# A change to a kernel

A Trainium2 kernel in raw Bass. Each change is traced through the code before it is run; then its result is given, and at the end why.

## The inputs

From the reference program:

~~~python
kernel_name = 'mk_xattn_ffn_d1_seqx_r4_4895b5'
~~~

The reference program's inputs, by name, type and shape:

~~~text
x: float32 [16, 112, 512]
ctx_2048: float32 [16, 375, 512]
mask_1xSxS2_ff0: float32 [1, 112, 375]
L0_xattn_Wq: float32 [512, 2048]
L0_xattn_bq: float32 [2048]
L0_xattn_Wk: float32 [512, 512]
L0_xattn_bk: float32 [512]
L0_xattn_Wv: float32 [512, 512]
L0_xattn_bv: float32 [512]
L0_xattn_Wo: float32 [2048, 512]
L0_xattn_qn_w: float32 [128]
L0_xattn_kn_w: float32 [128]
L0_ffn_router_w: float32 [512, 8]
L0_ffn_gate_w: float32 [8, 512, 512]
L0_ffn_up_w: float32 [8, 512, 512]
L0_ffn_down_w: float32 [8, 512, 512]
L0_ffn_shared_gate_w: float32 [512, 512]
L0_ffn_shared_up_w: float32 [512, 512]
L0_ffn_shared_down_w: float32 [512, 512]
~~~

## The kernel

This version passes the check below. Parts that the changes do not touch are left out, as marked.

~~~python
from contextlib import ExitStack
import numpy as np
import concourse.bass as bass
from concourse import mybir
F32 = mybir.dt.float32
F32R = mybir.dt.float32r
BF16 = mybir.dt.bfloat16
I32 = mybir.dt.int32
U32 = mybir.dt.uint32
ALU = mybir.AluOpType
ACT = mybir.ActivationFunctionType
AX_X = mybir.AxisListType.X
B, S, H = 16, 112, 512
SE = 375
NH, NKV, HD = 16, 4, 128
G = NH // NKV
KC = H // 128
# ... lines 18 to 21 left out
TOK = B * S
NT = TOK // 128
F = 512
FC = F // 128
E = 8
SLOTS = (TOK - E) // 128 + E
# ... lines 28 to 36 left out
def wait(eng, sem, value):
    if not isinstance(value, int) or value > 0:
        eng.wait_ge(sem, value)
def wait_apart(eng, passed, sem, value):
    eng.wait_ge(sem, value)
    eng.sem_inc(passed, 1)
def xattn_ffn_kernel(nc, x, ctxT, mask, wq, bq_rows, wk, bk_rows, wv, bv_cols, qn_col, kn_col, wo,
                     router, expert_w, shared_w, out):
    with ExitStack() as outer:
        def sb(name, shape, dt=F32, into=outer):
            return into.enter_context(nc.sbuf_tensor(name, shape, dt))
        def psum(name, shape, dt=F32):
            return outer.enter_context(nc.psum_tensor(name, shape, dt))
        def sem(name):
            return outer.enter_context(nc.semaphore(name))
# ... lines 52 to 57 stand in the diff
        a_small.close()
        router_sb = sb("router_sb", [128, KC, E])
        below = sb("below", [128, 128], BF16)
        ones = sb("ones", [128, 128], BF16)
        iota_e = sb("iota_e", [128, NT, E])
        slot_row = sb("slot_row", [128, SLOTS])
        chosen_b = sb("chosen_b", [128, NT, E], BF16)
        seen_b = sb("seen_b", [128, NT + 1, E], BF16)
        logits = sb("logits", [128, NT, E])
        best = sb("best", [128, NT])
        spare = sb("spare", [128, NT, E])
        lowest_at = sb("lowest_at", [128, NT])
        count_i = sb("count_i", [128, 3, E], I32)
        padded = sb("padded", [128, E])
        start = sb("start", [128, E + 1])
        place = sb("place", [128, NT])
        place_i = sb("place_i", [128, NT], I32)
        place_now = [sb(f"place_now{i}", [128, 1], I32) for i in range(2)]
        owner = sb("owner", [128, 2, SLOTS])
        owner_i = sb("owner_i", [128, SLOTS], I32)
        held_i = sb("held_i", [128, SLOTS], I32)
# ... lines 79 to 90 stand in the diff
        gathered = sb("gathered", [128, NT, H], F32, d_phase)
        base = sb("base", [128, NT, H], F32, d_phase)
        d_phase.close()
        wq_part = [sb(f"wq_{n}", [128, KC, NH * HD], F32R) for n in ("hi", "lo")]
        wide_part = wq_part
        a_phase = ExitStack()
        def a_sb(name, shape, dt=F32):
            return sb(name, shape, dt, a_phase)
        wk_part = [a_sb(f"wk_{n}", [128, KC, NKV * HD], F32R) for n in ("hi", "lo")]
        wv_part = [a_sb(f"wv_{n}", [128, KC, NKV * HD], F32R) for n in ("hi", "lo")]
        ctx_raw = a_sb("ctx_raw", [128, KC, SE])
        ctx_part = [a_sb(f"ctx_{n}", [128, KC, SE], F32R) for n in ("hi", "lo")]
        x_sb = a_sb("x_sb", [S, H])
# ... lines 104 to 120 left out
        a_phase.close()
        b_phase = ExitStack()
        b1_early = ExitStack()
        wo_stage = [sb(f"wo_stage{i}", [128, PIECE], F32, b1_early) for i in range(4)]
        at_raw = sb("at_raw", [128, NH, 128], F32, b1_early)
        at_part = [[sb(f"at_{n}{p}", [128, NH, 128], F32R, b1_early) for n in ("hi", "lo")] for p in range(2)]
        b1_early.close()
        sb("before_experts", [128, HELD_FIRST * 3 * KC * F - 2 * KC * NH * HD], F32, b_phase)
        sb("first_expert", [128, 3, KC, F], F32, b_phase)
        shared_raw = [sb(f"shared_raw{i}", [128, PIECE], F32, b_phase) for i in range(3)]
# ... lines 131 to 137 stand in the diff
        hT_f = sb("hT_f", [128, KC, 128], F32, b1_phase)
        b1_phase.close()
        b2_phase = ExitStack()
        h_in = [sb(f"h_in{p}", [128, H], F32, b2_phase) for p in range(2)]
        hT_part = [sb(f"hT_{n}", [128, KC, 128], F32R, b2_phase) for n in ("hi", "lo")]
        xs_out = [sb(f"xs_out{p}", [128, H], F32, b2_phase) for p in range(2)]
        mT_part = [sb(f"mT_{n}", [128, FC, 128], F32R, b2_phase) for n in ("hi", "lo")]
        mid_sb = sb("mid_sb", [128, F], F32, b2_phase)
        gate_sb = sb("gate_sb", [128, F], F32, b2_phase)
        b2_phase.close()
        b_phase.close()
        attended = nc.dram_tensor("attended", [128, NH, TOK], F32, kind="Internal").ap()
        h_dram = nc.dram_tensor("h_rows", [TOK, H], F32, kind="Internal").ap()
        xs_dram = nc.dram_tensor("xs_rows", [SLOTS * 128, H], F32, kind="Internal").ap()
        x2_dram = nc.dram_tensor("x2_rows", [TOK, H], F32, kind="Internal").ap()
        y_dram = nc.dram_tensor("y_rows", [SLOTS * 128, H], F32, kind="Internal").ap()
# ... lines 154 to 161 left out
        turn_ps = psum("turn_ps", [128, 512])
        pT_ps = [psum(f"pT_ps{i}", [128, 512]) for i in range(2)]
        o_ps = psum("o_ps", [128, 512])
        stage_loaded = [sem(f"stage_loaded{i}") for i in range(2)]
        consts_loaded, mask_loaded, ctx_loaded, x_loaded, o_stored = (
            sem(n) for n in ("consts_loaded", "mask_loaded", "ctx_loaded", "x_loaded", "o_stored"))
        w_hi, w_lo, made = sem("w_hi"), sem("w_lo"), sem("made")
        key_padded = sem("key_padded")
        ident_zeroed, ident_made, qws_made = sem("ident_zeroed"), sem("ident_made"), sem("qws_made")
        ctx_hi, ctx_lo = sem("ctx_hi"), sem("ctx_lo")
        ln_stats, ln_step, ln_rsqrt, x_normed, x_turned, xT_hi, xT_lo = (
            sem(n) for n in ("ln_stats", "ln_step", "ln_rsqrt", "x_normed", "x_turned", "xT_hi", "xT_lo"))
        q_proj, q_biased, q_squared, q_mean, q_rsqrt, q_normed, q_turned, qT_hi, qT_lo = (
            sem(n) for n in ("q_proj", "q_biased", "q_squared", "q_mean", "q_rsqrt", "q_normed", "q_turned", "qT_hi", "qT_lo"))
        k_proj, k_biased, k_squared, k_mean, k_rsqrt, k_normed, k_turned, kT_hi, kT_lo = (
            sem(n) for n in ("k_proj", "k_biased", "k_squared", "k_mean", "k_rsqrt", "k_normed", "k_turned", "kT_hi", "kT_lo"))
        v_proj, v_hi, v_lo = sem("v_proj"), sem("v_hi"), sem("v_lo")
        scored, masked, negated, exped, inverted, p_normed, p_turned, pT_hi, pT_lo, pv_done, o_made = (
            sem(n) for n in ("scored", "masked", "negated", "exped", "inverted", "p_normed", "p_turned",
                             "pT_hi", "pT_lo", "pv_done", "o_made"))
        b_consts, wo_hi, wo_lo, at_loaded, at_hi, at_lo, xin_loaded, projected, x_added = (
            sem(n) for n in ("b_consts", "wo_hi", "wo_lo", "at_loaded", "at_hi", "at_lo", "xin_loaded", "projected", "x_added"))
        wo_loaded = [sem(f"wo_loaded{i}") for i in range(4)]
        b_step, b_var, b_rsqrt, h_made, h_turned, hT_copied, routed, best_found, ranked = (
            sem(n) for n in ("b_step", "b_var", "b_rsqrt", "h_made", "h_turned", "hT_copied", "routed",
                             "best_found", "ranked"))
        tables, score_made, counted, plan, placed, owners, zeroed, rows_zeroed, shared_hi, shared_lo = (
            sem(n) for n in ("tables", "score_made", "counted", "plan", "placed", "owners", "zeroed", "rows_zeroed",
                             "shared_hi", "shared_lo"))
        h2_turned, hT_hi, hT_lo, gated, upped, silued, mid_made, mid_turned, mT_hi, mT_lo, shared_out, shared_added = (
            sem(n) for n in ("h2_turned", "hT_hi", "hT_lo", "gated", "upped", "silued", "mid_made", "mid_turned",
                             "mT_hi", "mT_lo", "shared_out", "shared_added"))
        xs_made = sem("xs_made")
        e_turned, eT_hi, eT_lo, e_silued, e_mid, e_mid_turned, emT_hi, emT_lo, y_made, chunk_hi, chunk_lo, chunk_used, act_passed = (
            sem(n) for n in ("e_turned", "eT_hi", "eT_lo", "e_silued", "e_mid", "e_mid_turned", "emT_hi", "emT_lo", "y_made",
# ... lines 197 to 203 stand in the diff
        shared_loaded = [sem(f"shared_loaded{i}") for i in range(3)]
        x2_stored, out_stored, experts_held, chosen_made = (
            sem(n) for n in ("x2_stored", "out_stored", "experts_held", "chosen_made"))
        dve_passed, pool_passed = sem("dve_passed"), sem("pool_passed")
        acc_made = sem("acc_made")
        now_copied, final_made = sem("now_copied"), sem("final_made")
        pieces = [(wk_part, None, wk), (wv_part, None, wv)] + [(wq_part, c, wq) for c in range(KC)]
        K_PIECE, V_PIECE, Q_PIECE = 1, 2, len(pieces)
        PIECES_BEFORE = {0: (0, 1), 1: (2, 3), 2: (4, 5)}
        V_TILE = {0: 0, 1: 1, 3: 2}
# ... lines 214 to 225 left out
        def run(eng, slot, tail):
# ... lines 227 to 231 left out
            with eng.Fori(1, B // 2 - 1) as pair:
# ... lines 233 to 235 left out
            for b in range(B - 2, B):
                for g in range(NKV):
                    slot(b, b % 2, g, True, b < B - 1)
# ... lines 239 to 248 left out
        def through(i, p, each=16):
            return (each // 2) * (i - p) + each
# ... lines 251 to 254 left out
        def rows(t, i):
            return t[bass.ds(i * 128, 128), :]
        def wo_high(act, pieces_now):
            act.wait_ge(q_proj, 4 * B)
            for c in pieces_now:
                act.wait_ge(wo_loaded[c], 16)
                nc.scalar.copy(wide_part[0][:, c, :], wo_stage[c][:]).then_inc(wo_hi, 1)
        def wo_low(dve, pieces_now):
            for c in pieces_now:
                dve.wait_ge(wo_hi, c + 1)
                nc.vector.tensor_tensor(wide_part[1][:, c, :], wo_stage[c][:], wide_part[0][:, c, :].bitcast(F32),
                                        ALU.subtract).then_inc(wo_lo, 1)
        def load_at(sp, i):
            sp.wait_ge(at_lo, i)
            sp.dma_start(at_raw[:], attended[:, :, bass.ds(i * 128, 128)]).then_inc(at_loaded, 16)
        def chunks_through(j, k):
            if isinstance(j, int) and j == 0:
                return k + 1
            if isinstance(j, int) and j == SLOTS:
# ... lines 274 to 279 left out
        GATE, UP, DOWN = range(KC), range(KC, 2 * KC), range(2 * KC, 3 * KC)
        def chunk_high(act, j, held, chunks):
            for k in chunks:
                before = chunks_through(j, k) - RING
                if not isinstance(before, int) or before > 0:
                    wait_apart(act, act_passed, chunk_used, before)
                nc.scalar.copy(chunk_part[k % RING][0][:], chunk_of(held, k)).then_inc(chunk_hi, 1)
        def chunk_low(dve, j, held, chunks):
            for k in chunks:
                dve.wait_ge(chunk_hi, chunks_through(j, k))
# ... lines 290 to 303 stand in the diff
                sp.dma_start(x_in[:], rows(x.rearrange("b s h -> (b s) h"), i)).then_inc(xin_loaded, 16)
                if not first:
                    store_h(i - 1, 1 - p)
            def store_h(i, p):
                sp.wait_ge(h_made, i + 1)
                sp.dma_start(rows(h_dram, i), h_out[p][:]).then_inc(h_stored[p], 16)
            steps(sp, NT, load_tile)
            sp.wait_ge(at_lo, NT)
            sp.wait_ge(projected, NT - 1)
            for n in range(3):
                sp.dma_start(shared_raw[n][:].rearrange("p (c n) -> p c n", c=KC),
                             shared_w[n].rearrange("(c p) n -> p c n", p=128)).then_inc(shared_loaded[n], 16)
            sp.wait_ge(rows_zeroed, 16)
            sp.wait_ge(h_stored[0], 8 * NT)
            sp.dma_start(h_in[0][:], rows(h_dram, 0)).then_inc(h_loaded[0], 16)
            store_h(NT - 1, (NT - 1) % 2)
            sp.wait_ge(h_stored[1], 8 * NT)
            def store_x2(i):
                sp.wait_ge(shared_added, i + 1)
                sp.dma_start(rows(x2_dram, i), layer(acc, i)).then_inc(x2_stored, 16)
            def load_h(i, p, first, last):
                if not first:
                    wait(sp, h2_turned, i - 1)
                    wait(sp, xs_made, i - 1)
                if not first:
                    sp.dma_start(h_in[p][:], rows(h_dram, i)).then_inc(h_loaded[p], 16)
                if not (isinstance(i, int) and i < 2):
                    store_x2(i - 2)
            steps(sp, NT, load_h)
            for i in range(NT - 2, NT):
# ... lines 334 to 344 stand in the diff
                sp.wait_ge(y_made, j + 2)
                sp.dma_start(rows(y_dram, j), y_out[:]).then_inc(y_stored, 16)
            steps(sp, SLOTS, block)
            store_y(SLOTS - 1)
            sp.wait_ge(y_made, SLOTS + 1)
            sp.wait_ge(x2_stored, 16 * NT)
            for i in range(0, NT, GATHERS):
                end = min(NT, i + GATHERS)
                sp.dma_start(base[:, i:end, :], x2_dram.rearrange("(t p) n -> p t n", p=128)[:, i:end, :]).then_inc(base_loaded[i // GATHERS], 16)
            for i in range(NT):
                sp.wait_ge(final_made, i + 1)
                sp.dma_start(rows(out.rearrange("b s h -> (b s) h"), i), gathered[:, i, :]).then_inc(out_stored, 16)
            sp.wait_ge(out_stored, 16 * NT)
# ... lines 358 to 365 stand in the diff
            def rsqrt(i, p, first, last):
                pool.wait_ge(b_var, i + 1)
                nc.gpsimd.tensor_tensor(ln_rs128, ln_var128, minus_half[:, 0:1], ALU.pow).then_inc(b_rsqrt, 1)
            steps(pool, NT, rsqrt)
            pool.wait_ge(placed, 1)
            pool.wait_ge(rows_zeroed, 16)
            def scatter(i, p, first, last):
                wait_apart(pool, pool_passed, xs_made, i + 1)
                nc.gpsimd.indirect_dma_start(out=xs_dram[:, :], out_offset=bass.IndirectOffsetOnAxis(ap=place_now[p][:, 0:1], axis=0),
                                             in_=xs_out[p][:], in_offset=None).then_inc(xs_stored[p], 16)
# ... lines 376 to 379 left out
            pool.wait_ge(x2_stored, 16 * NT)
# ... lines 381 to 383 left out
            for e in range(EARLY, E):
                if e == HELD:
                    wait_apart(pool, pool_passed, y_made, pool.value_load(count_i[0:1, 1, 0:1], min_val=0, max_val=NT) + 1)
                for n in range(3):
                    load_expert(pool, e, [n])
                    pool.wait_ge(expert_loaded[e], 16 * (n + 1))
                pool.sem_inc(experts_held, 1)
            pool.wait_ge(y_made, SLOTS + 1)
            pool.wait_ge(y_stored, 16 * SLOTS)
            for i in range(NT):
# ... lines 394 to 400 stand in the diff
            nc.gpsimd.iota(iota_e[:], pattern=[[0, NT], [1, E]], base=0, channel_multiplier=0, allow_small_or_imprecise_dtypes=True).then_inc(tables, 1)
            nc.gpsimd.iota(slot_row[:], pattern=[[128, SLOTS]], base=0, channel_multiplier=0, allow_small_or_imprecise_dtypes=True).then_inc(tables, 1)
            pool.wait_ge(tables, 5)
            nc.gpsimd.affine_select(out=below[:], in_=below[:], compare_op=ALU.is_gt, fill=0.0, base=0,
                                    pattern=[[1, 128]], channel_multiplier=-1).then_inc(tables, 1)
        def later_act(act):
            def high(i, p):
                if isinstance(i, int) and i == 1:
                    act.wait_ge(o_made, 4 * B)
                act.wait_ge(at_loaded, 16 * (i + 1))
                nc.scalar.copy(at_part[p][0][:], at_raw[:]).then_inc(at_hi, 1)
# ... lines 412 to 417 left out
            def copy_hT(i):
                if isinstance(i, int) and i == 0:
                    act.wait_ge(o_stored, 16 * 4 * B)
                act.wait_ge(h_turned, i + 1)
                nc.scalar.copy(hT_f[:].rearrange("p c n -> p (c n)"), turn_ps[:]).then_inc(hT_copied, 1)
            steps(act, NT, tile)
            def shared_high(n):
                act.wait_ge(shared_loaded[n], 16)
                act.wait_ge(projected, NT)
                nc.scalar.copy(wide_part[0][:, n, :], shared_raw[n][:]).then_inc(shared_hi, 1)
# ... lines 428 to 431 left out
            def hT_high(i):
                act.wait_ge(h2_turned, i + 1)
                nc.scalar.copy(hT_part[0][:].rearrange("p c n -> p (c n)"), turn_ps[:]).then_inc(hT_hi, 1)
            hT_high(0)
            act.wait_ge(shared_lo, 3)
            for e in range(1, EARLY):
                load_expert(act, e)
            def shared(i, p, first, last):
                act.wait_ge(gated, i + 1)
                wait(act, mid_made, i)
                nc.scalar.activation(gate_sb[:], score_ps[0][:], ACT.Silu).then_inc(silued, 1)
                if isinstance(i, int) and i == 1:
                    act.wait_ge(best_found, 1)
                    nc.scalar.activation(score[:], best[:], ACT.Sigmoid).then_inc(score_made, 1)
                if not last:
                    hT_high(i + 1)
                act.wait_ge(mid_turned, i + 1)
                nc.scalar.copy(mT_part[0][:].rearrange("p c n -> p (c n)"), pT_ps[0][:]).then_inc(mT_hi, 1)
            steps(act, NT, shared)
# ... lines 451 to 457 stand in the diff
                act.wait_ge(experts_held, owner_now + 1)
                chunk_high(act, j, held, GATE)
            def block_high(j):
                act.wait_ge(e_turned, j + 1)
                nc.scalar.copy(eT_part[0][:].rearrange("p c n -> p (c n)"), turn_ps[:]).then_inc(eT_hi, 1)
            def out_y(j):
                if isinstance(j, int) and j == SLOTS - 1:
                    act.wait_ge(chunk_used, 3 * KC * SLOTS)
                else:
                    act.wait_ge(chunk_used, chunks_through(j + 1, 3 * KC - 1))
                wait(act, y_stored, 16 * j)
# ... lines 469 to 474 stand in the diff
                wait(act, e_mid_turned, j)
                nc.scalar.activation(emid_sb[:], score_ps[0][:], ACT.Silu).then_inc(e_silued, 1)
                if not first:
                    chunk_high(act, j, place_of_slot(act, j - 1), DOWN)
                if not last:
                    block_high(j + 1)
                    gate_high(j + 1)
                act.wait_ge(e_mid_turned, j + 1)
                nc.scalar.copy(emT_part[0][:].rearrange("p c n -> p (c n)"), pT_ps[0][:]).then_inc(emT_hi, 1)
                if not first:
                    out_y(j - 1)
            steps(act, SLOTS, block)
            chunk_high(act, SLOTS, place_of_slot(act, SLOTS - 1), DOWN)
            out_y(SLOTS - 1)
        def later_dve(dve):
            def low(i, p):
                dve.wait_ge(at_hi, i + 1)
                nc.vector.tensor_tensor(at_part[p][1][:], at_raw[:], at_part[p][0][:].bitcast(F32), ALU.subtract).then_inc(at_lo, 1)
            def tile(i, p, first, last):
# ... lines 494 to 505 left out
                if not first:
                    wait(dve, h_stored[p], through(i - 2, p))
# ... lines 508 to 511 left out
            def hT_low(i):
                dve.wait_ge(hT_hi, i + 1)
                nc.vector.tensor_tensor(hT_part[1][:].rearrange("p c n -> p (c n)"), turn_ps[:],
# ... lines 515 to 549 left out
            def scale(i, p):
                dve.wait_ge(placed, 1)
                dve.wait_ge(h_loaded[p], through(i, p))
                if not (isinstance(i, int) and i < 2):
                    dve.wait_ge(xs_stored[p], through(i - 2, p))
# ... lines 555 to 558 left out
            def block_low(j):
                dve.wait_ge(eT_hi, j + 1)
                nc.vector.tensor_tensor(eT_part[1][:].rearrange("p c n -> p (c n)"), turn_ps[:],
# ... lines 562 to 564 left out
            def block(j, p, first, last):
# ... lines 566 to 570 left out
                nc.vector.tensor_tensor(emid_sb[:], score_ps[1][:], emid_sb[:], ALU.mult).then_inc(e_mid, 1)
# ... lines 572 to 579 left out
            steps(dve, SLOTS, block)
            chunk_low(dve, SLOTS, place_of_slot(dve, SLOTS - 1), DOWN)
# ... lines 582 to 586 left out
        def done(dve, ins):
            step_no[0] += 1
            ins.then_inc(plan, 1)
            dve.wait_ge(plan, step_no[0])
        def over_experts(t):
            return t.rearrange("p (t a) -> p t a", a=1).broadcast_to([128, NT, E])
        def over_tiles(t):
            return t.rearrange("p (a e) -> p a e", a=1).broadcast_to([128, NT, E])
# ... lines 595 to 633 left out
        def later_pe(pe):
# ... lines 635 to 645 left out
            def project(p, heads):
                for h in heads:
                    ins = products(pe, score_ps[p][:], [a[:, h, :] for a in at_part[p]],
                                   [w[:, h // 4, (h % 4) * H:(h % 4 + 1) * H] for w in wide_part], h == 0, h == NH - 1)
                if NH - 1 in heads:
                    ins.then_inc(projected, 1)
            def turn(i, p):
                pe.wait_ge(h_made, i + 1)
                wait(pe, hT_copied, i)
                for c in range(KC):
                    ins = nc.tensor.transpose(turn_ps[:, c * 128:(c + 1) * 128], h_out[p][:, c * 128:(c + 1) * 128], ident[:])
                ins.then_inc(h_turned, 1)
            def route(i):
# ... lines 659 to 661 left out
                for c in range(KC):
                    ins = nc.tensor.matmul(k_ps[:, bass.ds(i * E, E)], hT_f[:, c, :], router_sb[:, c, :], start=(c == 0), stop=(c == KC - 1))
                ins.then_inc(routed, 1)
# ... lines 665 to 672 left out
            def turn_h(i, p):
                pe.wait_ge(h_loaded[p], through(i, p))
                wait(pe, hT_lo, i)
                for c in range(KC):
                    ins = nc.tensor.transpose(turn_ps[:, c * 128:(c + 1) * 128], h_in[p][:, c * 128:(c + 1) * 128], ident[:])
                ins.then_inc(h2_turned, 1)
# ... lines 679 to 681 left out
            def shared_down(i):
# ... lines 683 to 686 left out
                for c in range(FC):
                    ins = products(pe, o_ps[:], [m[:, c, :] for m in mT_part], [w[:, c, :] for w in weights(2)], c == 0, c == FC - 1)
                ins.then_inc(shared_out, 1)
            def shared(i, p, first, last):
                pe.wait_ge(hT_lo, i + 1)
                wait(pe, mid_made, i)
                for n, done in ((0, gated), (1, upped)):
                    if isinstance(i, int) and i == 0:
                        pe.wait_ge(shared_lo, n + 1)
                    for c in range(KC):
                        ins = products(pe, score_ps[n][:], [t[:, c, :] for t in hT_part], [w[:, c, :] for w in weights(n)],
                                       c == 0, c == KC - 1)
                    ins.then_inc(done, 1)
                if isinstance(i, int) and i == 1:
                    rank()
                    shared_down(0)
                if not last:
                    turn_h(i + 1, 1 - p)
                if not (isinstance(i, int) and i < 2):
                    shared_down(i - 1)
                pe.wait_ge(mid_made, i + 1)
                wait(pe, mT_lo, i)
                for c in range(FC):
                    ins = nc.tensor.transpose(pT_ps[0][:, c * 128:(c + 1) * 128], mid_sb[:, c * 128:(c + 1) * 128], ident[:])
# ... lines 711 to 721 stand in the diff
                    pe.wait_ge(chunk_lo, chunks_through(j, k))
                    c = k % KC
                    products(pe, out, [t[:, c, :] for t in rows_part], [w[:] for w in chunk_part[k % RING]], c == 0, c == KC - 1).then_inc(chunk_used, 1)
            def down(j, step):
                pe.wait_ge(emT_lo, j + 1)
                if isinstance(j, int) and j == 0:
# ... lines 728 to 741 stand in the diff
                wait(pe, emT_lo, j)
                for c in range(FC):
                    ins = nc.tensor.transpose(pT_ps[0][:, c * 128:(c + 1) * 128], emid_sb[:, c * 128:(c + 1) * 128], ident[:])
                ins.then_inc(e_mid_turned, 1)
            steps(pe, SLOTS, block)
            down(SLOTS - 1, SLOTS)
        block = outer.enter_context(nc.Block())
        @block.sync
        def _(sp):
            sp.dma_start(ctx_raw[:], ctxT[0]).then_inc(ctx_loaded, 16)
# ... lines 752 to 761 left out
            def store(b, g, s):
                sp.wait_ge(o_made, s + 1)
                sp.dma_start(attended[:, g * G:(g + 1) * G, bass.ds(b * S, S)],
                             o_sb[:].rearrange("p (h n) -> p h n", h=G)).then_inc(o_stored, 16)
            def load(dst, src, b, to):
                at = src[b] if isinstance(b, int) else src[bass.ds(b, 1)].rearrange(
                    "a p n -> (a p) n" if len(src.shape) == 3 else "a p c n -> p (a c) n")
                sp.dma_start(dst, at).then_inc(to, 16)
            def slot(b, p, g, attend, ahead):
                s = 4 * b + g
                if attend and not (isinstance(s, int) and s == 0):
                    store(b if g else b - 1, (g - 1) % NKV, s - 1)
                if g == 3:
                    if not isinstance(b, int) or b + 2 < B:
                        sp.wait_ge(x_turned, b + 2)
                        load(x_sb[:], x, b + 2, x_loaded)
# ... lines 778 to 791 stand in the diff
                store(B - 1, NKV - 1, 4 * B - 1)
                sp.wait_ge(o_stored, 16 * 4 * B)
            run(sp, slot, tail)
            later_sp(sp)
# ... lines 796 to 801 stand in the diff
            nc.gpsimd.memset(ident[:], 0.0).then_inc(ident_zeroed, 1)
            pool.wait_ge(ident_zeroed, 1)
            nc.gpsimd.affine_select(out=ident[:], in_=ident[:], compare_op=ALU.not_equal, fill=1.0, base=0,
                                    pattern=[[-1, 128]], channel_multiplier=1).then_inc(ident_made, 1)
            pool.wait_ge(made, 1)
            def split_ctx(c):
                pool.wait_ge(ctx_hi, c + 1)
                nc.gpsimd.tensor_tensor(ctx_part[1][:], ctx_raw[:], ctx_part[0][:].bitcast(F32), ALU.subtract).then_inc(ctx_lo, 1)
            split_ctx(0)
            def slot(b, p, g, attend, ahead):
# ... lines 812 to 815 left out
                if ahead and g < 3:
# ... lines 817 to 819 left out
                    nc.gpsimd.tensor_tensor(k_sb[:].rearrange("p (h n) -> p h n", h=NKV), k_sb[:].rearrange("p (h n) -> p h n", h=NKV),
                                            k_rs.rearrange("p (h a) -> p h a", a=1).broadcast_to([TK, NKV, HD]), ALU.mult).then_inc(k_normed, 1)
# ... lines 822 to 824 left out
                if g == 3 and (not isinstance(b, int) or b + 2 < B):
# ... lines 826 to 829 left out
        def _(act):
            def weights_high(which):
                for j in which:
                    act.wait_ge(stage_loaded[j % 2], 16 * (j // 2 + 1))
                    nc.scalar.copy(piece_part(j, 0), stage[j % 2][:]).then_inc(w_hi, 1)
            weights_high(PIECES_BEFORE[0])
            def square(source, sums, rows, done, count, other, other_count):
                wait(act, done, count - 1)
                wait(act, other, other_count)
                for h in range(G):
                    at = slice(h * HD, (h + 1) * HD)
                    last = nc.scalar.activation(squares[0:rows, at], source[:, at], ACT.Square, accum_out=sums[:, h:h + 1])
                last.then_inc(done, 1)
            def slot(b, p, g, attend, ahead):
# ... lines 844 to 849 left out
                if next_q:
                    act.wait_ge(q_biased, s1 + 1)
                    square(q_sb, q_ss, S, q_squared, s1 + 1, k_squared, 3 * b1 + g * ahead)
                if ahead and g == 2:
                    act.wait_ge(x_turned, b1 + 1)
                    nc.scalar.copy(xT_part[0][:].rearrange("p c n -> p (c n)"), turn_ps[:, 0:KC * S]).then_inc(xT_hi, 1)
                if ahead and g > 0:
                    n = 3 * b1 + g
                    act.wait_ge(k_turned, n)
                    at = slice((g - 1) * TK, g * TK)
                    nc.scalar.activation(kT_part[1 - p][0][:, :, at], turn_ps[:, 0:NKV * TK].rearrange("p (h n) -> p h n", h=NKV),
                                         ACT.Copy, scale=kw_sb[:, 0:1]).then_inc(kT_hi, 1)
                if isinstance(b, int) and b == B - 1 and g >= 2:
                    wo_high(act, ((0,), (2,))[g - 2])
                if attend:
                    act.wait_ge(negated, s + 1)
                    for h in range(G):
                        nc.scalar.activation(probs[:, h, :], probs[:, h, :], ACT.Exp, bias=neg_top[:, h:h + 1],
# ... lines 868 to 873 stand in the diff
                if g == 0:
                    attended(attend, s, g)
                if ahead and g in V_TILE:
                    t = V_TILE[g]
                    act.wait_ge(v_proj, 3 * b1 + t + 1)
                    nc.scalar.copy(v_part[1 - p][0][:, t, :], k_ps[0:TK, :]).then_inc(v_hi, 1)
                if g > 0:
                    attended(attend, s, g)
                if next_q:
                    act.wait_ge(q_turned, s1 + 1)
                    nc.scalar.activation(qT_part[0][:], turn_ps[:, 0:G * S], ACT.Copy, scale=qws[:, 0:1]).then_inc(qT_hi, 1)
                if attend:
                    high_p(s, g, range(KT - 1))
            def high_p(s, g, tiles):
                for t in tiles:
                    act.wait_ge(p_turned, 3 * s + t + 1)
                    nc.scalar.copy(pT_part[0][:, t, :], pT_ps[(3 * g + t) % 2][0:TK, 0:G * S]).then_inc(pT_hi, 1)
            def attended(attend, s, g):
                if attend and not (isinstance(s, int) and s == 0):
                    out_of(s - 1, (g - 1) % NKV)
            def out_of(s, g):
                act.wait_ge(pv_done, s + 1)
                wait(act, o_stored, 16 * s)
# ... lines 897 to 904 stand in the diff
            later_act(act)
        @block.vector
        def _(dve):
            def split_ctx(c):
                dve.wait_ge(ctx_loaded, 16 * (c + 1))
                wait(dve, v_proj, 3 * c)
                nc.vector.tensor_copy(ctx_part[0][:], ctx_raw[:]).then_inc(ctx_hi, 1)
            split_ctx(0)
            def weights_low(which):
# ... lines 914 to 921 left out
            def scaled(rows, scales, done):
                for h in range(G):
                    at = slice(h * HD, (h + 1) * HD)
                    last = nc.vector.tensor_scalar(rows[:, at], rows[:, at], scales[:, h:h + 1], None, ALU.mult)
                last.then_inc(done, 1)
            def slot(b, p, g, attend, ahead):
# ... lines 928 to 931 left out
                if next_q:
                    dve.wait_ge(q_proj, s1 + 1)
                    gq = (g + 1) % NKV
                    nc.vector.tensor_tensor(q_sb[:], qv_ps[0:S, :], bq_sb[:, gq * G * HD:(gq + 1) * G * HD], ALU.add).then_inc(q_biased, 1)
                if attend and not (isinstance(s, int) and s == 0):
                    low_p(s - 1, (g - 1) % NKV, [KT - 1])
                for h in range(G):
                    if h == 2 and ahead and g == 2:
                        dve.wait_ge(xT_hi, b1 + 1)
                        nc.vector.tensor_tensor(xT_part[1][:].rearrange("p c n -> p (c n)"), turn_ps[:, 0:KC * S],
# ... lines 942 to 949 left out
                if ahead and g > 0:
# ... lines 951 to 953 left out
                    nc.vector.scalar_tensor_tensor(out=kT_part[1 - p][1][:, :, at], in0=turn_ps[:, 0:NKV * TK].rearrange("p (h n) -> p h n", h=NKV),
# ... lines 955 to 959 left out
                if g == 3 and (not isinstance(b, int) or b + 2 < B):
                    split_ctx(b + 2)
                if isinstance(b, int) and b == B - 1 and g >= 2:
                    wo_low(dve, (g - 2,))
# ... lines 964 to 968 left out
                        return
                    two = slice(2 * half, 2 * half + 2)
                    dve.wait_ge(exped, 4 * s + 2 * half + 2)
                    nc.vector.reciprocal(inv_total[:, two], total[:, two]).then_inc(inverted, 1)
                    dve.wait_ge(inverted, 2 * s + half + 1)
                    for h in (2 * half, 2 * half + 1):
                        nc.vector.tensor_scalar(probs[:, h, :], probs[:, h, :], inv_total[:, h:h + 1], None, ALU.mult).then_inc(p_normed, 1)
                weigh(0)
                if next_q:
# ... lines 978 to 983 stand in the diff
                if ahead and g == 0:
                    dve.wait_ge(x_loaded, 16 * (b1 + 1))
                    nc.vector.bn_stats(bn, x_sb[:]).then_inc(ln_step, 1)
                    wait_apart(dve, dve_passed, ln_step, 2 * b1 + 1)
                    nc.vector.bn_aggr(mv, bn).then_inc(ln_step, 1)
                    dve.wait_ge(ln_step, 2 * b1 + 2)
                    nc.vector.tensor_scalar(ln_var, mv[:, 1:2], LN_EPS, None, ALU.add).then_inc(ln_stats, 1)
                if ahead and g in V_TILE:
                    t = V_TILE[g]
# ... lines 993 to 998 left out
                if next_q:
                    dve.wait_ge(qT_hi, s1 + 1)
                    nc.vector.scalar_tensor_tensor(out=qT_part[1][:], in0=turn_ps[:, 0:G * S], scalar=qws[:, 0:1],
                                                   in1=qT_part[0][:].bitcast(F32), op0=ALU.mult, op1=ALU.subtract).then_inc(qT_lo, 1)
                if attend:
                    low_p(s, g, range(KT - 1))
            def low_p(s, g, tiles):
                for t in tiles:
                    dve.wait_ge(pT_hi, 3 * s + t + 1)
                    nc.vector.tensor_tensor(pT_part[1][:, t, :], pT_ps[(3 * g + t) % 2][0:TK, 0:G * S],
                                            pT_part[0][:, t, :].bitcast(F32), ALU.subtract).then_inc(pT_lo, 1)
            def tail():
# ... lines 1011 to 1017 stand in the diff
        def _(pe):
            pe.wait_ge(ident_made, 1)
            pe.wait_ge(key_padded, 4)
            def pv(b, s, g, p):
                pe.wait_ge(pT_lo, 3 * s + 3)
                pe.wait_ge(v_lo, 3 * b + 3)
                wait(pe, o_made, s)
                for t in range(KT):
                    v = [v_part[p][i][:, t, g * HD:(g + 1) * HD] for i in range(2)]
                    pT = [pT_part[i][:, t, :] for i in range(2)]
                    last = products(pe, o_ps[:, 0:G * S], v, pT, t == 0, t == KT - 1)
                last.then_inc(pv_done, 1)
            def turn_p(s, g, tiles):
                for t in tiles:
                    wait(pe, pT_lo, 3 * s + t - 1)
                    for h in range(G):
                        last = nc.tensor.transpose(pT_ps[(3 * g + t) % 2][0:TK, h * S:(h + 1) * S],
                                                   probs[:, h, t * TK:(t + 1) * TK], ident[0:S, 0:S])
                    last.then_inc(p_turned, 1)
            def project_q(b, g, b1, s1, chunks):
                if 0 in chunks:
                    pe.wait_ge(xT_lo, b1 + 1 if g == 3 else b + 1)
                    wait(pe, q_biased, s1)
# ... lines 1041 to 1048 left out
            def turn_x(b1, s):
# ... lines 1050 to 1052 left out
                for c in range(KC):
                    last = nc.tensor.transpose(turn_ps[:, c * S:(c + 1) * S], x_sb[:, c * 128:(c + 1) * 128], ident[0:S, 0:S])
# ... lines 1055 to 1078 left out
            def slot(b, p, g, attend, ahead):
# ... lines 1080 to 1089 left out
                for h in range(G):
# ... lines 1091 to 1098 left out
                    if h == 2 and ahead and g > 0:
# ... lines 1100 to 1103 left out
                        for hk in range(NKV):
                            last = nc.tensor.transpose(turn_ps[:, hk * TK:(hk + 1) * TK], k_sb[:, hk * HD:(hk + 1) * HD], ident[0:TK, 0:TK])
# ... lines 1106 to 1114 left out
                if ahead and g in (2, 3):
                    wait(pe, q_biased, s1 + 1)
                    pe.wait_ge(xT_lo, b1 + 1)
                    project_q(b if g == 2 else b1, (g + 1) % NKV, b1 if g == 2 else b1 + 1, s1 + 1, range(KC // 2))
                if next_q:
# ... lines 1120 to 1122 left out
                    for h in range(G):
                        last = nc.tensor.transpose(turn_ps[:, h * S:(h + 1) * S], q_sb[:, h * HD:(h + 1) * HD], ident[0:S, 0:S])
# ... lines 1125 to 1128 left out
            def tail():
                turn_p(4 * B - 1, NKV - 1, [KT - 1])
                pv(B - 1, 4 * B - 1, NKV - 1, 1)
            run(pe, slot, tail)
            later_pe(pe)
def kernel(x, ctx_2048, mask_1xSxS2_ff0, L0_xattn_Wq, L0_xattn_bq, L0_xattn_Wk, L0_xattn_bk, L0_xattn_Wv, L0_xattn_bv,
# ... lines 1135 to 1139 left out
    laid = {
        "x": np.asarray(x),
        "ctxT": ctx.reshape(B, SE, KC, 128).transpose(0, 3, 2, 1),
        "mask": np.asarray(mask_1xSxS2_ff0)[0],
        "wq": np.asarray(L0_xattn_Wq),
        "bq_rows": np.broadcast_to(np.asarray(L0_xattn_bq), (S, NH * HD)),
        "wk": np.asarray(L0_xattn_Wk),
        "bk_rows": np.broadcast_to(np.asarray(L0_xattn_bk), (TK, NKV * HD)),
# ... lines 1148 to 1163 left out
    out = nc.dram_tensor("out", (B, S, H), F32, kind="ExternalOutput").ap()
# ... lines 1165 to 1168 left out
~~~

## The check

Each version is built for the chip and then run in the instruction-level simulator with its race detector on. The run must end, and the outputs must be finite and agree with the reference within bounds. A version can fail by a data race, a semaphore race, a deadlock, NaN or inf, wrong values, a read of memory that it has not written, or a refusal by the build. The simulator fills memory that was never written with NaN and refuses most reads of bytes that still belong to an earlier tile. The race detector takes semaphore waits and drains, with what follows from them, as order. Queue order serves between TensorE's matmuls and transposes, except in the row-tile case below; on another engine it does not order a compute instruction's write after an earlier compute instruction's read, whatever the distance. It also counts as data races, when nothing orders them, two engines on one PSUM bank and 32-partition quadrant, reads included; two matmuls from different row tiles of one tiling mode into one bank and quadrant; and two Pool instructions in which different Q7 cores both read or both write the same 16 partitions, the cores being counted from each operand's start partition. A wait on an engine's compute instruction covers its earlier compute instructions. Most reads of SBUF or PSUM bytes last written under another tensor's name are refused, padding included.

## Change 1, to the kernel above

~~~diff
--- before.py
+++ after.py
@@ -52,6 +52,7 @@
         small = sb("small", [128, 64])
         ident = sb("ident", [128, 128])
         minus_half = sb("minus_half", [128, 4])
+        zeros = sb("zeros", [128, 128])
         a_small = ExitStack()
         bk_sb = sb("bk_sb", [TK, NKV * HD], F32, a_small)
         squares = sb("squares", [128, G * HD], BF16, a_small)
@@ -79,12 +80,11 @@
         score = sb("score", [128, NT])
         c_phase = ExitStack()
         expert_sb = sb("expert_sb", [128, HELD, 3, KC, F], F32, c_phase)
-        sb("still_base", [128, 2 * H], F32, c_phase)
-        block_in = sb("block_in", [128, H], F32, c_phase)
+        y_out = sb("y_out", [128, H], F32, c_phase)
+        emid_sb = sb("emid_sb", [128, F], F32, c_phase)
+        block_in = [sb(f"block_in{p}", [128, H], F32, c_phase) for p in range(2)]
         eT_part = [sb(f"eT_{n}", [128, KC, 128], F32R, c_phase) for n in ("hi", "lo")]
-        emid_sb = sb("emid_sb", [128, F], F32, c_phase)
         emT_part = [sb(f"emT_{n}", [128, FC, 128], F32R, c_phase) for n in ("hi", "lo")]
-        y_out = sb("y_out", [128, H], F32, c_phase)
         chunk_part = [[sb(f"chunk_{n}{r}", [128, F], F32R, c_phase) for n in ("hi", "lo")] for r in range(RING)]
         c_phase.close()
         d_phase = ExitStack()
@@ -131,7 +131,6 @@
         sb("third_expert", [128, 3, KC, F], F32, b_phase)
         acc = sb("acc", [128, NT, H], F32, b_phase)
         b1_phase = ExitStack()
-        zeros = sb("zeros", [128, H], F32, b1_phase)
         x_in = sb("x_in", [128, H], F32, b1_phase)
         x1 = [sb(f"x1_{p}", [128, H], F32, b1_phase) for p in range(2)]
         h_out = [sb(f"h_out{p}", [128, H], F32, b1_phase) for p in range(2)]
@@ -197,7 +196,7 @@
                              "chunk_hi", "chunk_lo", "chunk_used", "act_passed"))
         h_loaded, h_stored, xs_stored = (
             [sem(f"{n}{p}") for p in range(2)] for n in ("h_loaded", "h_stored", "xs_stored"))
-        block_loaded, y_stored = sem("block_loaded"), sem("y_stored")
+        block_loaded, y_stored = [sem(f"block_loaded{p}") for p in range(2)], sem("y_stored")
         expert_loaded = [sem(f"expert_loaded{e}") for e in range(E)]
         rows_gathered = [sem(f"rows_gathered{i}") for i in range(-(-NT // GATHERS))]
         base_loaded = [sem(f"base_loaded{i}") for i in range(-(-NT // GATHERS))]
@@ -290,14 +289,12 @@
                 nc.vector.tensor_tensor(chunk_part[k % RING][1][:], chunk_of(held, k), chunk_part[k % RING][0][:].bitcast(F32),
                                         ALU.subtract).then_inc(chunk_lo, 1)
         def later_sp(sp):
-            sp.wait_ge(zeroed, 1)
-            sp.dma_start(xs_dram.rearrange("(s p) n -> p s n", p=128),
-                         zeros[:].rearrange("p (s n) -> p s n", s=1).broadcast_to([128, SLOTS, H])).then_inc(rows_zeroed, 16)
+            sp.wait_ge(pv_done, 4 * B)
             sp.dma_start(router_sb[:], router.rearrange("(c p) e -> p c e", p=128)).then_inc(b_consts, 16)
             def load_tile(i, p, first, last):
-                if isinstance(i, int) and i == 1:
+                if isinstance(i, int) and i in (1, NT - 2, NT - 1):
                     sp.wait_ge(wo_lo, 4)
-                    load_expert(sp, 0)
+                    load_expert(sp, 0, [(1, NT - 2, NT - 1).index(i)])
                 if not first and not last:
                     load_at(sp, i + 1)
                 wait(sp, x_added, i)
@@ -334,11 +331,12 @@
                 store_x2(i)
             for p in range(2):
                 sp.wait_ge(xs_stored[p], 8 * NT)
-            load_block(sp, 0)
+            load_block(sp, 0, 0)
+            load_block(sp, 1, 1)
             def block(j, p, first, last):
-                if not last:
+                if not (isinstance(j, int) and j + 2 >= SLOTS):
                     sp.wait_ge(e_turned, j + 1)
-                    load_block(sp, j + 1)
+                    load_block(sp, j + 2, p)
                 if not first:
                     store_y(j - 1)
             def store_y(j):
@@ -358,8 +356,8 @@
         def load_expert(eng, e, matrices=range(3)):
             for n in matrices:
                 eng.dma_start(expert_sb[:, held_at(e), n], expert_w[n][e].rearrange("(c p) n -> p c n", p=128)).then_inc(expert_loaded[e], 16)
-        def load_block(sp, j):
-            sp.dma_start(block_in[:], rows(xs_dram, j)).then_inc(block_loaded, 16)
+        def load_block(sp, j, p):
+            sp.dma_start(block_in[p][:], rows(xs_dram, j)).then_inc(block_loaded[p], 16)
         def later_pool(pool):
             pool.wait_ge(pv_done, 4 * B)
             make_tables(pool)
@@ -394,7 +392,6 @@
                 nc.gpsimd.indirect_dma_start(out=gathered[:, i, :], out_offset=None, in_=y_dram[:, :],
                                              in_offset=bass.IndirectOffsetOnAxis(ap=place_i[:, i:i + 1], axis=0)).then_inc(rows_gathered[i // GATHERS], 16)
         def make_tables(pool):
-            nc.gpsimd.memset(zeros[:], 0.0).then_inc(zeroed, 1)
             nc.gpsimd.memset(ones[:], 1.0).then_inc(tables, 1)
             nc.gpsimd.memset(below[:], 1.0).then_inc(tables, 1)
             nc.gpsimd.memset(seen_b[:], 0.0).then_inc(tables, 1)
@@ -451,7 +448,6 @@
             act.sem_inc(y_made, 1)
             act.wait_ge(owners, 1)
             act.wait_ge(shared_out, NT)
-            act.wait_ge(x2_stored, 16 * NT)
             def gate_high(j):
                 owner_now = act.value_load(owner_i[0:1, bass.ds(j, 1)], min_val=0, max_val=E - 1)
                 held = place_of_slot(act, j)
@@ -469,6 +465,7 @@
                 nc.scalar.copy(y_out[:], o_ps[:]).then_inc(y_made, 1)
             block_high(0)
             gate_high(0)
+            act.wait_ge(x2_stored, 16 * NT)
             def block(j, p, first, last):
                 chunk_high(act, j, place_of_slot(act, j), UP)
                 act.wait_ge(chunk_used, chunks_through(j, KC - 1))
@@ -711,11 +708,11 @@
                 ins.then_inc(mid_turned, 1)
             steps(pe, NT, shared)
             shared_down(NT - 1)
-            def turn_block(j):
-                pe.wait_ge(block_loaded, 16 * (j + 1))
+            def turn_block(j, p):
+                pe.wait_ge(block_loaded[p], through(j, p))
                 wait(pe, eT_lo, j)
                 for c in range(KC):
-                    ins = nc.tensor.transpose(turn_ps[:, c * 128:(c + 1) * 128], block_in[:, c * 128:(c + 1) * 128], ident[:])
+                    ins = nc.tensor.transpose(turn_ps[:, c * 128:(c + 1) * 128], block_in[p][:, c * 128:(c + 1) * 128], ident[:])
                 ins.then_inc(e_turned, 1)
             def by_chunks(j, out, rows_part, chunks):
                 for k in chunks:
@@ -728,14 +725,14 @@
                     pe.wait_ge(shared_added, NT)
                 pe.wait_ge(y_made, j + 1)
                 by_chunks(step, o_ps[:], emT_part, DOWN)
-            turn_block(0)
+            turn_block(0, 0)
             def block(j, p, first, last):
                 pe.wait_ge(eT_lo, j + 1)
                 wait(pe, e_mid, j)
                 by_chunks(j, score_ps[0][:], eT_part, GATE)
                 by_chunks(j, score_ps[1][:], eT_part, UP)
                 if not last:
-                    turn_block(j + 1)
+                    turn_block(j + 1, 1 - p)
                 if not first:
                     down(j - 1, j)
                 pe.wait_ge(e_mid, j + 1)
@@ -778,14 +775,17 @@
                 if g == 0 and (not isinstance(b, int) or b + 2 < B):
                     sp.wait_ge(ctx_lo, b + 2)
                     load(ctx_raw[:], ctxT, b + 2, ctx_loaded)
+                if isinstance(b, int) and b == 1 and g == 0:
+                    sp.wait_ge(zeroed, 1)
+                    sp.dma_start(xs_dram.rearrange("(p s) (q n) -> p (s q) n", p=128, n=128),
+                                 zeros[:].rearrange("p (s n) -> p s n", s=1).broadcast_to([128, SLOTS * H // 128, 128])).then_inc(rows_zeroed, 16)
                 if isinstance(b, int) and b == B - 1 and g == 0:
                     sp.wait_ge(v_proj, 3 * B)
                     for c in range(4):
                         sp.dma_start(wo_stage[c][:].rearrange("p (h n) -> p h n", h=4),
                                      wo.rearrange("(h p) n -> p h n", p=128)[:, 4 * c:4 * c + 4, :]).then_inc(wo_loaded[c], 16)
-                if isinstance(b, int) and b == B - 1 and g == 3:
-                    sp.wait_ge(q_biased, 4 * B)
-                    sp.wait_ge(o_stored, 16 * (4 * B - 2))
+                if isinstance(b, int) and b == B - 1 and g == 1:
+                    sp.wait_ge(o_stored, 16 * (4 * B - 4))
                     sp.dma_start(at_raw[:], attended[:, :, 0:128]).then_inc(at_loaded, 16)
             def tail():
                 load_at(sp, 1)
@@ -796,6 +796,7 @@
         @block.gpsimd
         def _(pool):
             nc.gpsimd.memset(minus_half[:], -0.5).then_inc(made, 1)
+            nc.gpsimd.memset(zeros[:], 0.0).then_inc(zeroed, 1)
             for p in range(2):
                 for part in kT_part[p]:
                     nc.gpsimd.memset(part[:, :, SE:SE_EVEN].bitcast(F32), 0.0).then_inc(key_padded, 1)
@@ -868,6 +869,10 @@
                                              accum_out=total[:, h:h + 1]).then_inc(exped, 1)
                 if isinstance(b, int) and b == B - 1 and g == 2:
                     wo_high(act, (1,))
+                if isinstance(b, int) and b == B - 1 and g == 3:
+                    act.wait_ge(at_loaded, 16)
+                    act.wait_ge(q_biased, 4 * B)
+                    nc.scalar.copy(at_part[0][0][:], at_raw[:]).then_inc(at_hi, 1)
                 if ahead and g < 3:
                     act.wait_ge(k_biased, 3 * b1 + g + 1)
                     square(k_sb, k_ss, TK, k_squared, 3 * b1 + g + 1, q_squared, s1 + 1)
@@ -897,8 +902,6 @@
                 nc.scalar.activation(o_sb[:], o_ps[:, 0:G * S], ACT.Identity, bias=bv_sb[:, g:g + 1]).then_inc(o_made, 1)
             def tail():
                 high_p(4 * B - 1, NKV - 1, [KT - 1])
-                act.wait_ge(at_loaded, 16)
-                nc.scalar.copy(at_part[0][0][:], at_raw[:]).then_inc(at_hi, 1)
                 wo_high(act, (3,))
                 out_of(4 * B - 1, NKV - 1)
             run(act, slot, tail)
@@ -978,6 +981,8 @@
                     dve.wait_ge(q_rsqrt, s1 + 1)
                     scaled(q_sb, q_rs, q_normed)
                 weigh(1)
+                if isinstance(b, int) and b == B - 1 and g == 3:
+                    wo_low(dve, (2,))
                 if ahead and g < 3:
                     dve.wait_ge(k_squared, 3 * b1 + g + 1)
                     nc.vector.tensor_scalar(k_ms, k_ss, 1.0 / HD, RMS_EPS, ALU.mult, ALU.add).then_inc(k_mean, 1)
@@ -1011,7 +1016,7 @@
                 low_p(4 * B - 1, NKV - 1, [KT - 1])
                 dve.wait_ge(at_hi, 1)
                 nc.vector.tensor_tensor(at_part[0][1][:], at_raw[:], at_part[0][0][:].bitcast(F32), ALU.subtract).then_inc(at_lo, 1)
-                wo_low(dve, (2, 3))
+                wo_low(dve, (3,))
             run(dve, slot, tail)
             later_dve(dve)
         @block.tensor
~~~

### Trace

1. Hunks in order.
- `zeros` becomes an outer [128,128] tensor, 512 B per partition.
- `c_phase`: `still_base` goes, `y_out` and `emid_sb` take its bytes, `block_in` becomes two tiles.
- `b1_phase` loses its 2 KiB `zeros`.
- `block_loaded` becomes two semaphores.
- `later_sp`: the zero-fill DMA leaves, `pv_done` is awaited, expert 0 loads one matrix at each of i = 1, 12, 13.
- SP block loop, `load_block` and `turn_block`: prefetch of two blocks, parity added.
- `make_tables`: memset removed; Pool writes `zeros` at kernel start.
- Act: `x2_stored` wait moves behind `gate_high(0)`.
- SP slots: zero-fill at b=1, g=0; first `at_raw` load at b=15, g=1.
- Act: first `at_hi` copy moves into slot (15,3).
- DVE: `wo_low(2)` moves into slot (15,3).

2. Layout, in floats from the start of `wq_part` (also the start of `c_phase`). `wq_part` takes 2·4·2048 = 16384. `before_experts` ends at HELD_FIRST·6144, and its size is positive for HELD_FIRST = 3, which puts `first_expert` at 18432, `shared_raw` at 24576, `third_expert` at 30720 and `acc` at 36864–44032 (14 tiles of 512). HELD is left out. A `still_base` of exactly two tiles fits HELD = 7: `expert_sb` ends at 43008, so `still_base` covered `acc` tiles 12 and 13. On that reading `y_out` is now tile 12, `emid_sb` tile 13, `block_in` 44032 and 44544, `eT_part` 45056, `emT_part` 46080, `chunk_part` 47104. In `c_phase`, nine tiles before the ring become eight, so its end falls 2 KiB against the 512 B of `zeros`; `b1_phase` falls too. Only `a_phase` and `b2_phase` grow, by 512 B; their full totals cannot be formed.

3. Can `y_out` or `emid_sb` overwrite `acc` while `x2_dram` is being stored? The first write to `emid_sb` is the Silu in Act's `block(0)`; `y_out` is first written by `out_y(0)`. Both follow `act.wait_ge(x2_stored, 16 * NT)`, now just before `block`. DVE's in-place write of `emid_sb` follows `e_silued`. Closed.

4. What do `block_high(0)` and `gate_high(0)` now write before that wait? The b2 order is `h_in` 44032/44544, `hT_part` 45056/45568, `xs_out` 46080/46592, `mT_part` 47104/47616, `mid_sb` 48128, `gate_sb` 48640. So `eT_part` lies on `hT_part`, ring entry 0 on `mT_part`, entry 1 on `mid_sb` and `gate_sb`. None touches `acc`. Act has waited `shared_out` NT, behind all PE reads of those and behind the `mid_made` of the last tile. DVE's low halves wait `chunk_hi` or `eT_hi`, so they inherit this. Closed.

5. `load_block(sp, 0, 0)` and `load_block(sp, 1, 1)` write exactly `h_in[0]` and `h_in[1]`. Readers are PE `turn_h` and DVE `scale`. SP has waited `shared_added` NT in `store_x2(NT-1)`, which follows `shared_down(13)`, later on PE than `turn_h(13)`. The two `xs_stored` waits cover every scatter, each after its `xs_made`. `rows_zeroed` is waited by Pool before scattering. Closed.

6. Block counts. SLOTS = 1784//128 + 8 = 21. PE for j=0 waits `through(0,0)` = 16; j=1, p=1: 16; j=10: 96, six even loads; j=19: 160, ten odd loads; j=20: 176, eleven even loads. SP at j loads j+2 into the same parity after `e_turned` ≥ j+1, so the next load on a semaphore is issued only after PE met the earlier wait and read the tile. No two loads on one semaphore are in flight.

7. Ends of the SP loop: `if not (isinstance(j, int) and j + 2 >= SLOTS)`. This needs j = 19 as a Python int, otherwise block 21 would be read beyond `xs_dram`. The body of `steps` is left out. `run` leaves its last two batches unrolled (`range(B - 2, B)`), and the similar expert test on NT-2 assumes the same. For odd 21 the printed lines neither prove nor break it. This stays a residual risk.

8. Zero-fill. `xs_dram` as "(p s) (q n) -> p (s q) n": 2688 rows = 128·21, 512 = 4·128, giving [128, 84, 128]; s steps 512 and q steps 128, so the merge is regular. The source is `zeros` broadcast to 84·128 with SLOTS*H//128 = 84. Equal shapes, 512 B runs, 84 per partition and about 672 per engine, far below the limit the Trainium skill gives for descriptors per engine. Pool writes `zeros` whole, and SP waits `zeroed`. `zeros` is outer and never reused.
Is b = 1 an int in `run`? The Fori runs pairs from 1, and b = 14, 15 follow, so pairs 1–6 cover 2–13 and 0, 1 precede it. The lines themselves are left out, but the pairing points to static slots.

9. The removed `zeroed` wait also carried `pv_done` to SP. `sp.wait_ge(pv_done, 4 * B)` replaces it before `router_sb`. Pool's earlier results (`ctx_lo`, `k_normed` and the rsqrt values) feed PE products before that `pv_done`. The b1 tensors move down one tile: `x_in` is written after `pv_done` and all of `o_stored`; `x1` and `h_out` derive from `xin_loaded`, and `hT_f` has its own `o_stored` wait. Closed. `tables` still reaches 5 from ones, below, seen_b, iota_e, slot_row.

10. Early `at_raw` at s = 61: `store(15,0,60)` has been issued, and it waited `o_made` 61, whose `out_of(60)` waited `o_stored` 960. So 16·60 = 960 was met before store 60 could add to it. Tokens 0–127 need batches 0 and 1 only. No read of a live row, no ambiguous count.
Bytes: `at_raw` 24576–26624 lies over `ctx_raw` (from 24576, 1500 floats) and part of ctx hi. SP waited `v_proj` 3·B in g=0; the last V tile comes in slot (14,3), after the K tiles on PE. Dropping `q_biased` there is harmless.

11. `at_hi` in slot (15,3) writes `at_part[0][0]`, 26624–28672, over ctx hi and lo, both finished. It reads `at_raw` after `at_loaded` 16; the next load waits `at_lo` 1. `q_biased` 64 comes from DVE slot 62, so no cycle. The copy stands behind the exps that DVE's `weigh` needs. DVE's `at_lo` remains in its tail, behind the `pT_hi` 192 wait, so its write over `x_sb` and later bytes keeps its order.

12. `wo_low(2)` waits `wo_hi` 3. Act raises it in the order 0, 1 at g=2, then 2 early in slot 63, before the exps. DVE's order is 0, 1, 2, 3, so `wo_lo` counts are unchanged. Writing `wide_part[1]` follows `q_proj` 64 through `wo_high`. Closed.

13. Expert 0: matrix n lies over `wo_stage[n+1]` if it sits at `first_expert`. Each issue waits `wo_lo` 4, and `expert_loaded[0]` still reaches 48. NT-2 = 12 must be static, as in step 7.

14. Weighing: no fault follows from printed lines. The riskiest new access is `emid_sb`/`y_out` on the last `acc` tiles, closed by the moved `x2_stored` wait. What stays open is unseen: the static tail of `steps` for 21 slots, and 512 B of space in `a_phase`. The forecast is a pass.

Verdict before the run: it passes the check (chance of passing: 81 in 100).

### Result

The version failed with a data race.

~~~text
RaceCondition: Single-core race (core 0)
READ(x_in) without proper synchronization with prior op WRITE(h_in0) that updates h_loaded0 to 16, but this READ only waited on h_loaded0 >= 0. The prior op is SDMA packets on HWDGE queue of SP (qSPDynamicHW) engines 0,1,2,3,4,5,6,7,8,9,10,11,12,13,14,15 (#161 on engine 0).
Prior Instruction I-316 :  SP DMACopy wait:S[h_stored0]>=112 out=[dt.float32@h_in0_set:[[512, 128], [1, 512]]] in=[dt.float32@h_rows_set:[[512, 128], [1, 512]]] queue=qSPDynamicHW mode=Copy oob_is_err=True cce_op=AluOpType.bypass single_packet=False ant_dge_precooked=True  update:S[h_loaded0]+=16
Current Instruction I-4806 : DVE TensorTensor wait:S[xin_loaded]>=224 out=[dt.float32@x1_1_set:[[512, 128], [1, 512]]] in=[dt.float32@score_ps1_set:[[512, 128], [1, 512]], dt.float32@x_in_set:[[512, 128], [1, 512]]] op=AluOpType.add  update:S[x_added]++1
~~~

## Trying a fix

The prior op is SP's load of `h_in[0]`, which waits `h_stored0` >= 112; the current op is DVE's add of tile 13, which waits `xin_loaded` >= 224 and reads `x_in`. Removing the 512-float `zeros` from `b1_phase` moved `x_in` from 44544 to 44032, where `h_in[0]` starts. SP's waits before that load (`projected` NT-1, `rows_zeroed`, `h_stored[0]` 8*NT) cover tiles up to 12, not the last `x_added`. The slide also puts `h_out[1]` under `xs_out[0]`; `scale(0)` prints no wait for `h_stored[1]`, likely a second hazard. A repair must keep the old pairing of the two phases. A wait for `x_added` NT would cure only `x_in`; one unused tile before it restores every `b1_phase` offset.

~~~diff
--- before.py
+++ after.py
@@ -132,4 +132,5 @@
         acc = sb("acc", [128, NT, H], F32, b_phase)
         b1_phase = ExitStack()
+        sb("under_h_in0", [128, H], F32, b1_phase)
         x_in = sb("x_in", [128, H], F32, b1_phase)
         x1 = [sb(f"x1_{p}", [128, H], F32, b1_phase) for p in range(2)]
~~~

`h_in[0]` then lies on a tile that nothing in `b1_phase` touches, and `x_in` lies under `h_in[1]`, whose load follows `h_made` NT. `b1_phase` ends at 47616 floats, below the 49152 of `b2_phase`, so the peak does not grow. No count changes. What remains is a fault that the first one hid: the tail of `steps` for 21 slots, or the overlays of `block_in` and the ring. These looked ordered, so a pass is likelier than not. Chance of passing: 82 in 100.

The patched version passed the check.

The run confirms that the reported race is gone and that no other fault shows in the check; it was not run on a chip. The unused tile cures the fault without an added wait and gives up only the 2 KiB that `b1_phase` had lost, still below the end of `b2_phase`. The try's "likely a second hazard" leans on left-out lines. `scale` waits `placed`, which likely follows `rank()`, and so `h_loaded[1]` and SP's `h_stored[1]` wait. The try's "must keep the old pairing" is therefore stricter than anything shown: a wait for `x_added` NT before the early load orders the reported pair, and may have been enough; it was not run.

## Why change 1 failed

Only semaphore waits and drains, with what follows from them, order an SP DMA against a DVE read: that is the check's rule. Before the change the early load hit only `zeros`, guarded by `rows_zeroed`. A chip is exposed too: the Trainium skill's architecture page says that engines synchronise only through semaphores. Tile 13 could add row block 0 of `h_rows` in place of its own rows (not run).

The trace in hindsight. Step 9's "Closed" is false for `x_in`. Its sentence "The b1 tensors move down one tile: `x_in` is written after `pv_done` and all of `o_stored`" is true, but it checks the new bytes of `x_in` only against earlier tenants, never against the next one. Step 4 had already put `h_in` at 44032, just where `acc` ends in step 2.

The printed lines were enough: `b1_phase.close()` before `b2_phase = ExitStack()`, `h_in` first in it, and the SP load of `h_in[0]` placed before `store_h(NT - 1, (NT - 1) % 2)`, so that it can run ahead of tile 13's end. The `rows_zeroed` wait beside it hinted that `zeros` had been the intended tenant of those bytes.

Step 5 treated `h_in` only as bytes taken over by `block_in`. Step 14's "no fault follows from printed lines" was false, and it named the wrong riskiest access. Step 2's "Only `a_phase` and `b2_phase` grow" was also wrong, since `d_phase` and `b1_early` end 512 B higher too, but that has no part in this failure. The open points in steps 7 and 13 did not produce it either: the patched version passes with those lines untouched.

To carry over. When a tensor in an overlaid region is removed or resized, recompute which tensor of the following phase now covers each one that moved. Check the first writes to those bytes in that phase, prefetches included, against the last reads and writes of the earlier one.
